# A change to a kernel

A Trainium2 kernel in Tile for eight cores. Each change is traced through the code before it is run; then its result is given, and at the end why.

## The inputs

From the reference program:

~~~python
kernel_name = 'mk_prb_d1_jaxref_r4_b132f3'
~~~

The reference program's inputs, by name, type and shape, before any split over the cores:

~~~text
L0_attn_x: bfloat16 [4, 2048, 256]
L0_attn_Wq: bfloat16 [256, 1024]
L0_attn_bq: bfloat16 [1024]
L0_attn_Wk: bfloat16 [256, 1024]
L0_attn_bk: bfloat16 [1024]
L0_attn_Wv: bfloat16 [256, 1024]
L0_attn_bv: bfloat16 [1024]
L0_attn_Wo: bfloat16 [1024, 256]
L0_attn_bo: bfloat16 [256]
L0_ffn_Wq: bfloat16 [256, 256]
L0_ffn_routers: bfloat16 [255, 256]
L0_ffn_leaf_keys: bfloat16 [256, 256]
L0_ffn_leaf_values: bfloat16 [256, 256]
L0_ffn_Wout_w: bfloat16 [256, 256]
L0_ffn_Wout_b: bfloat16 [256]
~~~

## The kernel

This version passes the check below.

~~~python
import concourse.bass as bass
import concourse.tile as tile
from concourse import mybir
from concourse.libnrt import get_dma_mask_from_physical, logical_to_physical_core_id
BF = mybir.dt.bfloat16
F32 = mybir.dt.float32
ACTF = mybir.ActivationFunctionType
ALU = mybir.AluOpType
EPS_LN = 1e-5
EPS_DEN = 1e-6
NCH = 8
NARM = 128
GROUPS = [(0, 2), (2, 4), (4, 6), (6, 7), (7, 8)]
def input_shard_spec():
    return {"L0_attn_x": (("core_a", "core_b"), "hbm", None)}
def _peer(arm, rank):
    base = arm.logical - arm.logical % 8
    phys = logical_to_physical_core_id(base + rank, arm.node_id_4)
    return phys % 8, arm.pa.rid, get_dma_mask_from_physical(int(arm) % 128, phys)
def kernel(tc, ins, outs):
    nc = tc.nc
    x = ins["L0_attn_x"]
    out = outs[0]
    outv = out.rearrange("b (h c p) f -> (b h) p c f", h=2, c=NCH, p=128)
    row = lambda b: b.rearrange("(o n) -> o n", o=1)
    with (
        tc.sbuf_pool(name="sb", bufs=1) as sb,
        tc.sbuf_pool(name="wk", bufs=3) as wk,
        tc.psum_pool(name="pbig", bufs=3) as pbig,
        tc.psum_pool(name="pt", bufs=2) as pt,
        tc.manual_schedule(),
    ):
        X = sb.tile([128, NCH, 256], BF, name="X")
        xv = x.rearrange("b (c p) f -> p (b c) f", p=128)
        W = {n: sb.tile([128, 2, 1024], BF, name="W" + n) for n in "kvq"}
        R = {n: sb.tile([128, 1024], BF, name="R" + n) for n in "kv"}
        R["q"] = R["k"]
        brow = {n: sb.tile([1, 1024], BF, name="brow" + n) for n in "kv"}
        brow["q"] = brow["k"]
        Wo = sb.tile([128, 8, 256], BF, name="Wo")
        FWq = sb.tile([128, 2, 256], BF, name="FWq")
        RT_n = sb.tile([128, 2, 256], BF, name="RT_n")
        LV = sb.tile([128, 2, 256], BF, name="LV")
        WO2 = sb.tile([128, 2, 256], BF, name="WO2")
        b1 = sb.tile([128, 256], BF, name="b1")
        b2 = sb.tile([128, 256], BF, name="b2")
        ident = sb.tile([128, 128], BF, name="ident")
        mask = sb.tile([128, 2, 4, 128], BF, name="mask")
        neg1 = sb.tile([128, 1], F32, name="neg1")
        epsln = sb.tile([128, 1], F32, name="epsln")
        junk = sb.tile([128, 1], F32, name="junk")
        Rst = sb.tile([128, 8, 65], BF, name="Rst")
        XN = sb.tile([128, NCH, 256], BF, name="XN")
        Vx = sb.tile([128, NCH, 16, 65], BF, name="Vx")
        nc.sync.dma_start(out=X[:, 0:2, :], in_=xv[:, 0:2, :])
        nc.scalar.dma_start(out=X[:, 2:4, :], in_=xv[:, 2:4, :])
        nc.sync.dma_start(out=X[:, 4:6, :], in_=xv[:, 4:6, :])
        nc.scalar.dma_start(out=X[:, 6:8, :], in_=xv[:, 6:8, :])
        nc.vector.memset(neg1[:], -1.0)
        nc.vector.memset(epsln[:], EPS_LN)
        nc.vector.memset(XN[:, :, 0:1], 1.0)
        nc.vector.memset(RT_n[:, 1, :], 0.0)
        nc.scalar.activation(out=junk[:], in_=epsln[:], func=ACTF.Sqrt, bias=epsln[:])
        nc.gpsimd.memset(ident[:], 1.0)
        nc.gpsimd.affine_select(out=ident[:], in_=ident[:], pattern=[[1, 128]], compare_op=ALU.is_equal,
                                fill=0.0, base=0, channel_multiplier=-1)
        kv = lambda w: w.rearrange("(k p) n -> p k n", p=128)
        def load_w(n, eng):
            w, b = ins["L0_attn_W" + n], ins["L0_attn_b" + n]
            eng.dma_start(out=W[n][:], in_=kv(w))
            eng.dma_start(out=R[n][:], in_=w[0:1, :].to_broadcast([128, 1024]))
            eng.dma_start(out=brow[n][:], in_=row(b))
        wkd = ins["L0_attn_Wk"]
        for h in range(2):
            hs = slice(h * 512, (h + 1) * 512)
            nc.sync.dma_start(out=W["k"][:, :, hs], in_=kv(wkd)[:, :, hs])
            nc.sync.dma_start(out=R["k"][:, hs], in_=wkd[0:1, hs].to_broadcast([128, 512]))
            if h == 0:
                nc.sync.dma_start(out=brow["k"][:], in_=row(ins["L0_attn_bk"]))
        nc.gpsimd.memset(Rst[:], 0.0)
        nc.gpsimd.memset(Vx[:, :, :, 64:65], 1.0)
        nc.gpsimd.dma_start(out=FWq[:], in_=kv(ins["L0_ffn_Wq"]))
        rt = ins["L0_ffn_routers"]
        nc.gpsimd.dma_start(out=RT_n[:, 0, :], in_=rt[0:128, :])
        nc.gpsimd.dma_start(out=RT_n[0:127, 1, :], in_=rt[128:255, :])
        load_w("v", nc.sync)
        nc.sync.dma_start(out=LV[:], in_=kv(ins["L0_ffn_leaf_values"]))
        nc.sync.dma_start(out=WO2[:], in_=kv(ins["L0_ffn_Wout_w"]))
        nc.sync.dma_start(out=b1[:], in_=row(ins["L0_attn_bo"]).to_broadcast([128, 256]))
        nc.sync.dma_start(out=b2[:], in_=row(ins["L0_ffn_Wout_b"]).to_broadcast([128, 256]))
        nc.sync.dma_start(out=Wo[:], in_=ins["L0_attn_Wo"].rearrange("(t p) n -> p t n", p=128))
        land = [sb.tile([128, 8, b - a, 256], BF, name=f"land{g}") for g, (a, b) in enumerate(GROUPS)]
        with tc.collective(replica_groups=[list(range(8))],
                           shared_outs=[Rst[:]] + [l[:] for l in land], sems=1 + len(GROUPS)) as cc:
            xnT = sb.tile([128, 2, 1024], BF, name="xnT")
            st6 = sb.tile([128, NCH, 6], F32, name="st6")
            mv = sb.tile([128, NCH, 2], F32, name="mv")
            rs = sb.tile([128, NCH], F32, name="rs")
            def warm(n):
                pw = pbig.tile([128, 2, 512], F32, name="warm", tag="big")
                for i in range(n):
                    nc.tensor.matmul(pw[:, 0, 0:128], lhsT=ident[:], rhs=ident[:], start=True, stop=True)
            def ln_a(h):
                cr = range(4 * h, 4 * h + 4)
                for c in cr:
                    nc.vector.bn_stats(out=st6[:, c, :], in_=X[:, c, :])
                    if c % 4:
                        nc.vector.bn_aggr(out=mv[:, c - 1, :], in_=st6[:, c - 1, :])
                nc.vector.bn_aggr(out=mv[:, 4 * h + 3, :], in_=st6[:, 4 * h + 3, :])
                nc.scalar.activation(out=rs[:, 4 * h:4 * h + 4], in_=mv[:, 4 * h:4 * h + 4, 1], func=ACTF.Sqrt,
                                     bias=epsln[:])
            def ln_b(q):
                c0 = 2 * q
                if q % 2 == 0:
                    nc.vector.reciprocal(rs[:, c0:c0 + 4], rs[:, c0:c0 + 4])
                for c in (c0, c0 + 1):
                    nc.vector.tensor_scalar(out=XN[:, c, 1:256], in0=X[:, c, 1:256], scalar1=mv[:, c, 0:1],
                                            scalar2=rs[:, c:c + 1], op0=ALU.subtract, op1=ALU.mult)
                warm(4)
                ptx = pt.tile([128, 2, 2, 128], BF, name="ptx", tag="pt")
                for ci in range(2):
                    for k in range(2):
                        nc.tensor.transpose(ptx[:, k, ci, :], XN[:, c0 + ci, k * 128:(k + 1) * 128], ident[:])
                dst = xnT[:, :, q * 256:(q + 1) * 256]
                src = ptx[:].rearrange("p k c t -> p k (c t)")
                if q == 3:
                    nc.vector.tensor_copy(dst, src)
                else:
                    nc.scalar.copy(dst, src)
            def prep_w(n, eng, h0=0, h1=1024):
                w = h1 - h0
                eng.tensor_tensor(out=W[n][:, :, h0:h1], in0=W[n][:, :, h0:h1],
                                  in1=R[n][:, h0:h1].unsqueeze(1).to_broadcast([128, 2, w]), op=ALU.subtract)
                (nc.vector if n == "k" else eng).tensor_scalar_add(W[n][0:1, 0, h0:h1], brow[n][:, h0:h1], 0.0 if n == "v" else 1.0)
            fq = sb.tile([128, 2, 256], BF, name="fq")
            f0 = sb.tile([128, 2], F32, name="f0")
            warm(24)
            ln_a(0)
            ln_a(1)
            nc.scalar.activation(out=junk[:], in_=neg1[:], func=ACTF.Exp, bias=neg1[:])
            for q in range(3):
                ln_b(q)
            prep_w("k", nc.gpsimd, 0, 512)
            ln_b(3)
            prep_w("k", nc.gpsimd, 512, 1024)
            load_w("q", nc.sync)
            nc.gpsimd.tensor_copy(f0[:], FWq[:, :, 0])
            for k in range(2):
                nc.gpsimd.tensor_scalar(out=fq[:, k, :], in0=FWq[:, k, :], scalar1=f0[:, k:k + 1], scalar2=None,
                                        op0=ALU.subtract)
            prep_w("v", nc.gpsimd)
            nc.gpsimd.memset(mask[:], 1.0)
            nc.gpsimd.affine_select(out=mask[:], in_=mask[:], pattern=[[0, 2], [0, 4], [1, 128]], compare_op=ALU.is_ge,
                                    fill=0.0, base=0, channel_multiplier=-1)
            bs = sb.tile([128, 256], F32, name="bs")
            nc.gpsimd.tensor_tensor(out=bs[:], in0=b1[:], in1=b2[:], op=ALU.add)
            nc.gpsimd.tensor_scalar_mul(bs[:], bs[:], 1.0 / 256)
            prep_w("q", nc.gpsimd)
            cs = lambda c: slice(c * 128, (c + 1) * 128)
            KT = sb.tile([128, 8, 1024], BF, name="KT")
            QT = sb.tile([128, 8, 1024], BF, name="QT")
            def proj(w, dst, t):
                ps = pbig.tile([128, 2, 512], F32, name="psj", tag="big")
                for half in range(2):
                    for k in range(2):
                        nc.tensor.matmul(ps[:, half, :], lhsT=w[:, k, t * 128:(t + 1) * 128],
                                         rhs=xnT[:, k, half * 512:(half + 1) * 512],
                                         start=(k == 0), stop=(k == 1))
                e = wk.tile([128, 1024], BF, name="e")
                psf = ps[:].rearrange("p a b -> p (a b)")
                nc.scalar.activation(out=e[:], in_=psf, func=ACTF.Exp, bias=neg1[:])
                nc.vector.scalar_tensor_tensor(out=dst[:, t, :], in0=e[:], scalar=1.0, in1=psf,
                                               op0=ALU.min, op1=ALU.max)
            def transpose_w(src, name):
                p = pt.tile([128, 2, 2, 128], BF, name="pw", tag="pt")
                for k in range(2):
                    for m in range(2):
                        nc.tensor.transpose(p[:, k, m, :], src[:, m, k * 128:(k + 1) * 128], ident[:])
                d = sb.tile([128, 2, 256], BF, name=name)
                nc.scalar.copy(d[:], p[:].rearrange("p k m n -> p k (m n)"))
                return d
            G = sb.tile([128, 2, 256], BF, name="G")
            P = sb.tile([128, 2, 256], BF, name="P")
            ff = {}
            def ffn_g1():
                ff["rtT"] = transpose_w(RT_n, "rtT")
            def ffn_g2():
                pg = pt.tile([128, 2, 256], F32, name="pg", tag="pt")
                for cb in range(2):
                    for k in range(2):
                        nc.tensor.matmul(pg[:, cb, :], lhsT=fq[:, k, cb * 128:(cb + 1) * 128], rhs=ff["rtT"][:, k, :],
                                         start=(k == 0), stop=(k == 1))
                nc.scalar.copy(G[:], pg[:])
            def ffn_p1():
                ff["lvT"] = transpose_w(LV, "lvT")
                ff["woT"] = transpose_w(WO2, "woT")
            def ffn_p2():
                pp = pt.tile([128, 2, 256], F32, name="pp", tag="pt")
                for mb in range(2):
                    for k in range(2):
                        nc.tensor.matmul(pp[:, mb, :], lhsT=ff["lvT"][:, k, mb * 128:(mb + 1) * 128],
                                         rhs=ff["woT"][:, k, :], start=(k == 0), stop=(k == 1))
                nc.vector.scalar_tensor_tensor(out=P[:], in0=pp[:], scalar=1.0 / 256,
                                               in1=bs[:].unsqueeze(1).to_broadcast([128, 2, 256]),
                                               op0=ALU.mult, op1=ALU.add)
            T = sb.tile([128, NCH, 256], F32, name="T")
            def gates(cp):
                pz = pt.tile([128, 2, 256], F32, name="pz", tag="pt")
                for ci in range(2):
                    c = 2 * cp + ci
                    for k in range(2):
                        nc.tensor.matmul(pz[:, ci, :], lhsT=xnT[:, k, c * 128:(c + 1) * 128], rhs=G[:, k, :],
                                         start=(k == 0), stop=(k == 1))
                nc.scalar.activation(out=T[:, 2 * cp:2 * cp + 2, :], in_=pz[:], func=ACTF.Tanh, scale=0.5)
            lp = [sb.tile([128, NCH, 1 << l], BF, name=f"lp{l}") for l in range(9)]
            nc.gpsimd.memset(lp[0][:], 1.0)
            def tree(l):
                n = 1 << l
                nv = lp[l + 1][:].rearrange("p c (n two) -> p c n two", two=2)
                nc.vector.scalar_tensor_tensor(out=nv[:, :, :, 1], in0=T[:, :, n - 1:2 * n - 1], scalar=1.0,
                                               in1=lp[l][:], op0=ALU.add, op1=ALU.mult)
                nc.vector.scalar_tensor_tensor(out=nv[:, :, :, 0], in0=lp[l][:], scalar=2.0,
                                               in1=nv[:, :, :, 1], op0=ALU.mult, op1=ALU.subtract)
            lpT = sb.tile([128, 2, 1024], BF, name="lpT")
            def lptr(cp):
                pl = pt.tile([128, 2, 2, 128], BF, name="pl", tag="pt")
                for k in range(2):
                    for ci in range(2):
                        nc.tensor.transpose(pl[:, k, ci, :], lp[8][:, 2 * cp + ci, k * 128:(k + 1) * 128], ident[:])
                nc.scalar.copy(lpT[:, :, cp * 256:(cp + 1) * 256], pl[:].rearrange("p k c t -> p k (c t)"))
            Sb = sb.tile([128, NCH, 8, 65], BF, name="Sb")
            Sf = [sb.tile([128, 8, 65], F32, name=f"Sf{i}") for i in range(2)]
            KTOK = {}
            def ktr(c):
                ptk = pt.tile([128, 8, 128], BF, name="ptk", tag="pt")
                for t in range(8):
                    nc.tensor.transpose(ptk[:, t, :], KT[:, t, cs(c)], ident[:])
                kt = wk.tile([128, 8, 128], BF, name="kt")
                if c < 4:
                    nc.vector.tensor_copy(kt[:], ptk[:])
                else:
                    nc.scalar.copy(kt[:], ptk[:])
                KTOK[c] = kt
            def vproj(c):
                ps = pbig.tile([128, 2, 512], F32, name="psv", tag="big")
                for half in range(2):
                    for k in range(2):
                        nc.tensor.matmul(ps[:, half, :], lhsT=xnT[:, k, cs(c)],
                                         rhs=W["v"][:, k, half * 512:(half + 1) * 512],
                                         start=(k == 0), stop=(k == 1))
                nc.scalar.copy(Vx[:, c, :, 0:64], ps[:].rearrange("p a (h e) -> p (a h) e", e=64))
            def state(c):
                kt = KTOK.pop(c)
                pst = pbig.tile([128, 2, 512], F32, name="pst", tag="big")
                psv_ = pst[:, :, 0:260].rearrange("p a (b e) -> p a b e", e=65)
                for t in range(8):
                    for par in range(2):
                        nc.tensor.matmul(psv_[par * 64:(par + 1) * 64, t // 4, t % 4, :],
                                         lhsT=kt[:, t, par * 64:(par + 1) * 64],
                                         rhs=Vx[:, c, 2 * t + par, :], start=True, stop=True)
                curv = Sf[c % 2][:].rearrange("p (a b) e -> p a b e", a=2)
                prevv = Sf[(c + 1) % 2][:].rearrange("p (a b) e -> p a b e", a=2)
                if c == 0:
                    nc.vector.tensor_copy(curv, psv_)
                else:
                    nc.vector.tensor_tensor(out=curv, in0=psv_, in1=prevv, op=ALU.add)
                nc.gpsimd.tensor_copy(Sb[:, c, :, :], Sf[c % 2][:])
            for t in range(7):
                proj(W["k"], KT, t)
                if t == 4:
                    ffn_g1()
                if t == 5:
                    ffn_p1()
                if t == 6:
                    ffn_g2()
            vproj(0)
            proj(W["k"], KT, 7)
            vproj(1)
            ktr(0)
            tree_at = {2: (0, 1, 2, 3), 3: (4,), 4: (5,), 5: (6,), 6: (7,)}
            for c in range(NCH):
                if c + 2 < NCH:
                    vproj(c + 2)
                if c + 1 < NCH:
                    ktr(c + 1)
                if c in (0, 1):
                    gates(2 * c)
                    gates(2 * c + 1)
                state(c)
                if c == 1:
                    ffn_p2()
                for l in tree_at.get(c, ()):
                    tree(l)
                if 3 <= c < 7:
                    proj(W["q"], QT, c - 3)
            for arm in tc.SwitchCoreId([mybir.EngineType.Pool], n=NARM):
                r = arm.logical % 8
                if r % 2 == 0:
                    pid, rid, m = _peer(arm, r + 1)
                    cc.remote_dma(Rst[:], Sb[:, NCH - 1, :, :], remote_sem=cc.sems[0], pid=pid,
                                  routing_id=rid, dma_engine_mask=m)
                else:
                    src = logical_to_physical_core_id(arm.logical - 1, arm.node_id_4)
                    m = get_dma_mask_from_physical(src, int(arm) % 128)
                    cc.wait_inc(cc.sems[0], bin(m).count("1"), acquire=[Rst[:]])
            SP = sb.tile([128, NCH, 8, 65], BF, name="SP")
            def mk_sp(c):
                if c == 0:
                    nc.vector.tensor_copy(SP[:, 0], Rst[:])
                else:
                    (nc.vector if c < 2 else nc.gpsimd).tensor_tensor(out=SP[:, c], in0=Sb[:, c - 1], in1=Rst[:], op=ALU.add)
            F = sb.tile([128, NCH, 256], BF, name="F")
            AM, ON, OT, PF = {}, {}, {}, {}
            def scores(u):
                c, g = divmod(u, 2)
                pa = pbig.tile([128, 2, 4, 128], F32, name="pa", tag="big")
                for p in range(4):
                    t = 4 * g + p
                    for par in range(2):
                        rows = slice(par * 64, par * 64 + 64)
                        nc.tensor.matmul(pa[:, par, p, :], lhsT=KT[rows, t, cs(c)], rhs=QT[rows, t, cs(c)],
                                         start=True, stop=True)
                am = wk.tile([128, 2, 4, 128], BF, name="am")
                nc.vector.tensor_tensor(out=am[:, 0], in0=pa[:, 0], in1=mask[:, 0], op=ALU.mult)
                nc.scalar.copy(am[:, 1], pa[:, 1])
                nc.gpsimd.affine_select(out=am[:, 1], in_=am[:, 1], pattern=[[0, 4], [1, 128]],
                                        compare_op=ALU.is_ge, fill=0.0, base=0, channel_multiplier=-1)
                AM[u] = am
            def inter(u):
                c, g = divmod(u, 2)
                p_ = pbig.tile([128, 2, 512], F32, name="pn", tag="big")
                v = p_[:, :, 0:260].rearrange("p a (b e) -> p a b e", e=65)
                for p in range(4):
                    t = 4 * g + p
                    for par in range(2):
                        rows = slice(par * 64, par * 64 + 64)
                        nc.tensor.matmul(v[:, par, p, :], lhsT=QT[rows, t, cs(c)], rhs=SP[rows, c, t, :],
                                         start=(p == 0), stop=False)
                return v
            def intra(u, v):
                c, g = divmod(u, 2)
                am = AM.pop(u)
                if g == 0:
                    ON[c] = wk.tile([128, 16, 64], BF, name="On")
                On = ON[c]
                for par in range(2):
                    for p in range(4):
                        t = 4 * g + p
                        nc.tensor.matmul(v[:, par, p, :], lhsT=am[:, par, p, :], rhs=Vx[:, c, 2 * t + par, :],
                                         start=False, stop=(p == 3))
                rden = wk.tile([128, 2, 4], F32, name="rden")
                nc.vector.tensor_scalar_add(rden[:], v[:, :, :, 64], EPS_DEN)
                nc.vector.reciprocal(rden[:], rden[:])
                nc.vector.tensor_tensor(
                    out=On[:, 8 * g:8 * g + 8, :].rearrange("p (b a) e -> p a b e", a=2),
                    in0=v[:, :, :, 0:64], in1=rden[:].unsqueeze(3).to_broadcast([128, 2, 4, 64]), op=ALU.mult)
            def otr(u):
                c, g = divmod(u, 2)
                po = pt.tile([128, 4, 128], BF, name="po", tag="pt")
                Of = ON[c][:].rearrange("p (t a) e -> p t (a e)", a=2)
                for p in range(4):
                    nc.tensor.transpose(po[:, p, :], Of[:, 4 * g + p, :], ident[:])
                ot = wk.tile([128, 4, 128], BF, name="ot")
                if u == 2 * NCH - 1:
                    nc.vector.tensor_copy(ot[:], po[:])
                else:
                    nc.scalar.copy(ot[:], po[:])
                OT[u] = ot
            def outproj(u):
                c, g = divmod(u, 2)
                ot = OT.pop(u)
                if g == 0:
                    PF[c] = pt.tile([128, 256], F32, name="pf", tag="pt")
                pf = PF[c]
                if g == 0:
                    for k in range(2):
                        nc.tensor.matmul(pf[:], lhsT=lpT[:, k, cs(c)], rhs=P[:, k, :], start=(k == 0), stop=False)
                for p in range(4):
                    nc.tensor.matmul(pf[:], lhsT=ot[:, p, :], rhs=Wo[:, 4 * g + p, :], start=False,
                                     stop=(g == 1 and p == 3))
                if g == 1:
                    nc.vector.tensor_tensor(out=F[:, c, :], in0=pf[:], in1=X[:, c, :], op=ALU.add)
                    send(c)
            def send(c):
                for g, (a, b) in enumerate(GROUPS):
                    if b != c + 1:
                        continue
                    for arm in tc.SwitchCoreId([mybir.EngineType.Pool, mybir.EngineType.SP], n=NARM):
                        r = arm.logical % 8
                        if r:
                            pid, rid, m = _peer(arm, 0)
                            cc.remote_dma(land[g][:, r, :, :], F[:, a:b, :], remote_sem=cc.sems[1 + g],
                                          pid=pid, routing_id=rid, dma_engine_mask=m)
                        else:
                            tot = 0
                            for s in range(1, 8):
                                sp = logical_to_physical_core_id(arm.logical + s, arm.node_id_4)
                                tot += bin(get_dma_mask_from_physical(sp, int(arm) % 128)).count("1")
                            nc.sync.dma_start(out=outv[0, :, a:b, :], in_=F[:, a:b, :])
                            cc.wait_inc(cc.sems[1 + g], tot, acquire=[land[g][:]])
                            for d in range(a, b):
                                nc.sync.dma_start(out=outv[1:8, :, d, :].rearrange("s p f -> p s f"),
                                                  in_=land[g][:, 1:8, d - a, :])
            proj(W["q"], QT, 4)
            scores(0)
            proj(W["q"], QT, 5)
            lptr(0)
            proj(W["q"], QT, 6)
            mk_sp(0)
            mk_sp(1)
            proj(W["q"], QT, 7)
            intra(0, inter(0))
            lptr(1)
            scores(1)
            NU = 2 * NCH
            for u in range(1, NU):
                if u >= 2:
                    otr(u - 2)
                if u + 1 < NU:
                    scores(u + 1)
                if u // 2 + 2 < NCH and (u % 2 == 0 or u == 1):
                    mk_sp(u // 2 + 2)
                intra(u, inter(u))
                if u >= 2:
                    outproj(u - 2)
                if u in (1, 2):
                    lptr(u + 1)
            otr(NU - 2)
            otr(NU - 1)
            outproj(NU - 2)
            outproj(NU - 1)
~~~

## The check

Each version is built for the chip and then run in the instruction-level simulator with its race detector on. The run must end, and the outputs must be finite and agree with the reference within bounds. A version can fail by a data race, a semaphore race, a deadlock, NaN or inf, wrong values, a read of memory that it has not written, or a refusal by the build. The simulator fills memory that was never written with NaN and refuses most reads of bytes that still belong to an earlier tile. Tile gives a tile its slot at its first write; tiles of one tag take their slots in the order in which the code first writes them, while other ready work may be reordered; a deadlock over slots is found when the kernel is built. The race detector takes semaphore waits and drains, with what follows from them, as order. Queue order serves between TensorE's matmuls and transposes, except in the row-tile case below; on another engine it does not order a compute instruction's write after an earlier compute instruction's read, whatever the distance. It also counts as data races, when nothing orders them, two engines on one PSUM bank and 32-partition quadrant, reads included; two matmuls from different row tiles of one tiling mode into one bank and quadrant; and two Pool instructions in which different Q7 cores both read or both write the same 16 partitions, the cores being counted from each operand's start partition. A wait on an engine's compute instruction covers its earlier compute instructions. Most reads of SBUF or PSUM bytes last written under another tensor's name are refused, padding included.

## Change 1, to the kernel above

~~~diff
--- before.py
+++ after.py
@@ -116,14 +116,16 @@
                 for c in (c0, c0 + 1):
                     nc.vector.tensor_scalar(out=XN[:, c, 1:256], in0=X[:, c, 1:256], scalar1=mv[:, c, 0:1],
                                             scalar2=rs[:, c:c + 1], op0=ALU.subtract, op1=ALU.mult)
-                warm(4)
-                ptx = pt.tile([128, 2, 2, 128], BF, name="ptx", tag="pt")
+                if q < 2:
+                    ptx = pbig.tile([128, 2, 2, 128], BF, name="ptx", tag="big")
+                else:
+                    ptx = pt.tile([128, 2, 2, 128], BF, name="ptx", tag="pt")
                 for ci in range(2):
                     for k in range(2):
                         nc.tensor.transpose(ptx[:, k, ci, :], XN[:, c0 + ci, k * 128:(k + 1) * 128], ident[:])
                 dst = xnT[:, :, q * 256:(q + 1) * 256]
                 src = ptx[:].rearrange("p k c t -> p k (c t)")
-                if q == 3:
+                if q % 2:
                     nc.vector.tensor_copy(dst, src)
                 else:
                     nc.scalar.copy(dst, src)
@@ -140,7 +142,8 @@
             nc.scalar.activation(out=junk[:], in_=neg1[:], func=ACTF.Exp, bias=neg1[:])
             for q in range(3):
                 ln_b(q)
-            prep_w("k", nc.gpsimd, 0, 512)
+                if q == 1:
+                    prep_w("k", nc.gpsimd, 0, 512)
             ln_b(3)
             prep_w("k", nc.gpsimd, 512, 1024)
             load_w("q", nc.sync)
@@ -205,7 +208,7 @@
                                                op0=ALU.mult, op1=ALU.add)
             T = sb.tile([128, NCH, 256], F32, name="T")
             def gates(cp):
-                pz = pt.tile([128, 2, 256], F32, name="pz", tag="pt")
+                pz = pbig.tile([128, 2, 256], F32, name="pz", tag="big")
                 for ci in range(2):
                     c = 2 * cp + ci
                     for k in range(2):
@@ -216,10 +219,11 @@
             nc.gpsimd.memset(lp[0][:], 1.0)
             def tree(l):
                 n = 1 << l
+                eng = nc.gpsimd if l == 7 else nc.vector
                 nv = lp[l + 1][:].rearrange("p c (n two) -> p c n two", two=2)
-                nc.vector.scalar_tensor_tensor(out=nv[:, :, :, 1], in0=T[:, :, n - 1:2 * n - 1], scalar=1.0,
+                eng.scalar_tensor_tensor(out=nv[:, :, :, 1], in0=T[:, :, n - 1:2 * n - 1], scalar=1.0,
                                                in1=lp[l][:], op0=ALU.add, op1=ALU.mult)
-                nc.vector.scalar_tensor_tensor(out=nv[:, :, :, 0], in0=lp[l][:], scalar=2.0,
+                eng.scalar_tensor_tensor(out=nv[:, :, :, 0], in0=lp[l][:], scalar=2.0,
                                                in1=nv[:, :, :, 1], op0=ALU.mult, op1=ALU.subtract)
             lpT = sb.tile([128, 2, 1024], BF, name="lpT")
             def lptr(cp):
@@ -236,7 +240,7 @@
                 for t in range(8):
                     nc.tensor.transpose(ptk[:, t, :], KT[:, t, cs(c)], ident[:])
                 kt = wk.tile([128, 8, 128], BF, name="kt")
-                if c < 4:
+                if c < 2 or c >= 5:
                     nc.vector.tensor_copy(kt[:], ptk[:])
                 else:
                     nc.scalar.copy(kt[:], ptk[:])
@@ -258,13 +262,14 @@
                         nc.tensor.matmul(psv_[par * 64:(par + 1) * 64, t // 4, t % 4, :],
                                          lhsT=kt[:, t, par * 64:(par + 1) * 64],
                                          rhs=Vx[:, c, 2 * t + par, :], start=True, stop=True)
-                curv = Sf[c % 2][:].rearrange("p (a b) e -> p a b e", a=2)
+                curv = (Sf[c % 2][:] if c < NCH - 1 else Sb[:, c]).rearrange("p (a b) e -> p a b e", a=2)
                 prevv = Sf[(c + 1) % 2][:].rearrange("p (a b) e -> p a b e", a=2)
                 if c == 0:
                     nc.vector.tensor_copy(curv, psv_)
                 else:
                     nc.vector.tensor_tensor(out=curv, in0=psv_, in1=prevv, op=ALU.add)
-                nc.gpsimd.tensor_copy(Sb[:, c, :, :], Sf[c % 2][:])
+                if c < NCH - 1:
+                    nc.gpsimd.tensor_copy(Sb[:, c, :, :], Sf[c % 2][:])
             for t in range(7):
                 proj(W["k"], KT, t)
                 if t == 4:
@@ -277,7 +282,7 @@
             proj(W["k"], KT, 7)
             vproj(1)
             ktr(0)
-            tree_at = {2: (0, 1, 2, 3), 3: (4,), 4: (5,), 5: (6,), 6: (7,)}
+            tree_at = {2: (0, 1, 2, 3, 4), 3: (5, 6, 7)}
             for c in range(NCH):
                 if c + 2 < NCH:
                     vproj(c + 2)
@@ -291,8 +296,8 @@
                     ffn_p2()
                 for l in tree_at.get(c, ()):
                     tree(l)
-                if 3 <= c < 7:
-                    proj(W["q"], QT, c - 3)
+                if 2 <= c:
+                    proj(W["q"], QT, c - 2)
             for arm in tc.SwitchCoreId([mybir.EngineType.Pool], n=NARM):
                 r = arm.logical % 8
                 if r % 2 == 0:
@@ -401,16 +406,14 @@
                             for d in range(a, b):
                                 nc.sync.dma_start(out=outv[1:8, :, d, :].rearrange("s p f -> p s f"),
                                                   in_=land[g][:, 1:8, d - a, :])
-            proj(W["q"], QT, 4)
+            proj(W["q"], QT, 6)
             scores(0)
-            proj(W["q"], QT, 5)
+            proj(W["q"], QT, 7)
             lptr(0)
-            proj(W["q"], QT, 6)
+            lptr(1)
             mk_sp(0)
             mk_sp(1)
-            proj(W["q"], QT, 7)
             intra(0, inter(0))
-            lptr(1)
             scores(1)
             NU = 2 * NCH
             for u in range(1, NU):
~~~

### Trace

1. The diff by hunk.
 - `ln_b`: `warm(4)` goes. `ptx` for q = 0, 1 moves from tag "pt" to tag "big" (`pbig`, 3 slots). The evacuation is on Vector for q = 1, 3 and on Scalar for q = 0, 2.
 - `prep_w("k", nc.gpsimd, 0, 512)` moves up, after `ln_b(1)`.
 - `gates`: `pz` moves to tag "big".
 - `tree(7)` moves to `nc.gpsimd`, touching `T`, `lp[7]` and `lp[8]`.
 - `ktr`: the `kt` copy is on Vector for c = 0, 1, 5, 6, 7 and on Scalar for c = 2, 3, 4.
 - `state(7)`: Vector writes `Sb[:, 7]` directly, and the Pool copy is skipped.
 - `tree_at` becomes c = 2: levels 0–4, c = 3: levels 5–7.
 - Q projections start at c = 2.
 - The tail is reordered: projections 6 and 7, and `lptr(1)` before `intra(0)`.

2. PSUM sizes. The largest "big" tile is `[128, 2, 512]` F32, 4096 bytes, so three slots take 6 banks. "pt" has `ptk` at 8·128·2 = 2048 bytes, so two slots take 2 banks. The total is 8 of 8. The new "big" tenants are `ptx` at 2·2·128·2 = 1024 bytes and `pz` at 2·256·4 = 2048 bytes. Neither raises a slot's size. No SBUF tile is added.

3. `ptx` in "big". The tiles in order are `warm` (24 matmuls, never read), ptx q = 0, ptx q = 1, then the first `psj`. The three slots hold the first three, and `psj` for t = 0 takes the one that `warm` leaves. Could a later `psj` land on a ptx not yet evacuated? Its writer waits for the release, which follows `nc.scalar.copy(dst, src)` or `nc.vector.tensor_copy(dst, src)`. Both copies stand directly after the transposes. Each transpose writes 128 contiguous bf16 from an even offset, so the 4-byte pairing of a PE transpose is harmless, and the four fill 1024 bytes. The copy reads exactly those.

4. Stale written-bits. The Trainium skill's PSUM page says a matmul with `first_mm` clears the bits of its bank and quadrants. Every later "big" group opens a bank with `start`: `psj` by `start=(k == 0)`, `inter` by `start=(p == 0)` per bank `par`. Nothing accumulates on the transpose's bytes.

5. Does anything need the deleted `warm(4)`? Its `pw` is read nowhere, and it held a slot only. `ident` is still made by Pool and awaited by the transposes themselves. Closed.

6. Moved `prep_w`. Pool subtracts `R["k"][:, 0:512]` from `W["k"]`; Vector then writes `W["k"][0:1, 0, 0:512]` from `brow["k"]`. The DMAs for these are issued before the collective opens: W half 0, R half 0 and brow in the h = 0 trip. Vector now waits on Pool between `ln_b(1)` and `ln_b(2)`. Does Pool's work there wait on a later Vector instruction? Its inputs are only DMA-written tiles, so no cycle. `load_w("q", ...)`, which overwrites `R["k"]` and `brow["k"]` under their alias, still stands after both k halves.

7. `pz` in "big", first trips. At c = 0: `vproj(2)`, `gates(0)`, `gates(1)`, `state(0)` take four successive "big" tiles over three slots. `pst` must wait for psv(2)'s copy on Scalar, which precedes the Tanh calls on that queue and needs PE work already issued. At c = 1 the same with `vproj(3)`, `gates(2)`, `gates(3)`, `state(1)`. At c = 5: `vproj(7)`, `state(5)`, `psj` t = 3; the latter has readers on Scalar and then Vector, both after its matmuls. No reader stands behind a writer that needs its slot. Within `pz`, ci = 0 ends both k steps before ci = 1's `start` clears the bank, and the first sum's data stays.

8. `tree`. The gates run at c = 0 (cp 0, 1) and c = 1 (cp 2, 3), so `T` is whole before c = 2. Levels 0–4 fill `lp[1]`..`lp[5]`; at c = 3 levels 5 and 6 fill `lp[6]`, `lp[7]` on Vector, then 7 on Pool fills `lp[8]`.

9. Is Pool allowed these operands? `T[:, :, 127:255]` is [128, 8, 128] F32 in SBUF, `lp[7]` is [128, 8, 128] bf16 in SBUF, and the output is a stride-2 bf16 half of `lp[8]` in SBUF. No PSUM operand occurs, so the ban on Pool in PSUM is not met. The Trainium skill does not say outright whether the scalar-tensor-tensor form runs on Pool; Pool already does `tensor_tensor` and two-operand `tensor_scalar` work here. This remains a small open risk.

10. Pool against itself in `tree(7)`. The second instruction reads `nv[:, :, :, 1]`, which the first wrote. The Trainium skill's GPSIMD page says consecutive Pool instructions do not bar one core from another, but all operands start at partition 0 and span 128, so core k touches 16k..16k+15 in both. The read after write is seen by Tile, which sets the wait. The second writes only even elements, which the first neither reads nor writes. `lptr` on PE reads `lp[8]` through a tracked cross-engine wait.

11. Does Pool's longer queue close a cycle? Its order is Sb copy 3, `tree(7)`, Sb copies 4, 5, 6, switch. `tree(7)` needs Vector's level 6, issued before `state(4)`. Vector at `state(5)` writes `Sf[1]` after Pool's copy 3, and at `state(6)` writes `Sf[0]` after copy 4, behind `tree(7)`, whose inputs are already due. Every wait points back in program order.

12. `ktr`. `kt` has 3 slots; c = 0 and c = 3 share one, with Vector then Scalar as writers. The Scalar write waits for PE's reads in `state(0)`, and those followed the Vector write. The `ptk` bank is read by one engine per chunk, so two readers never meet there.

13. `state(7)`. `curv` is `Sb[:, 7]`, [128, 8, 65], viewed as [128, 2, 4, 65], which matches `psv_` and `prevv`. `prevv` is `Sf[0]`, F32, written at c = 6. The sum is rounded once to bf16, as the separate copy did. It has one PSUM input, and this is an elementwise add, not a reduction.

14. Who reads `Sb[:, 7]`? `mk_sp(c)` reads `Sb[:, c - 1]`, at most index 6. The only reader is `cc.remote_dma(Rst[:], Sb[:, NCH - 1, :, :], ...)` under a Pool-only switch. Its producer is now Vector, so Pool needs a cross-engine wait. The operand is passed under its own tile name, and `send` has the same relation: `F` is written on Vector and read by a remote DMA in a switch on Pool and SP. Tile tracks it. Receive counts on `cc.sems[0]` are untouched.

15. Q projections. c = 2..7 give t = 0..5; the tail adds 6 and 7, so each of eight is done once. `W["q"]` is prepared on Pool before any Sb copy. `scores(0)` and `inter(0)` need t = 0..3; `scores(1)` needs 4..7 and follows `proj(..., 7)`.

16. Tail. `lptr(0)` and `lptr(1)` take the two "pt" slots, each copied on Scalar at once. Then `lptr(2)` is at u = 1 and `lptr(3)` at u = 2. `outproj` for c = 4 first comes at u = 10, after all of `lpT`. `mk_sp(0)` and `mk_sp(1)` still precede `inter(0)`, and `mk_sp(2)`, `mk_sp(3)` follow at u = 1, 2.

17. Weighing. Slots, order and values close everywhere. The riskiest new access is the remote DMA's read of the Vector-written `Sb[:, 7]`, closed by the tracked operand in `cc.remote_dma(Rst[:], Sb[:, NCH - 1, :, :], ...)`. The remaining doubt is a build refusal of the Pool instruction in `tree(7)`, for which no printed rule speaks. The forecast is a pass.

Verdict before the run: it passes the check (chance of passing: 82 in 100).

### Result

The version was refused by the build.

~~~text
ValueError: I-600: Engine Pool is invalid for TensorScalarPtr instruction. Must be DVE. A scalar_tensor_tensor runs only on the Vector engine (DVE), and the compiler refuses the program. Use nc.vector.scalar_tensor_tensor
~~~

## Trying a fix

Step 9 left this open as its small build risk. The message settles it: I-600 refuses engine Pool for the TensorScalarPtr instruction of `eng.scalar_tensor_tensor`, which Pool gets through `eng = nc.gpsimd if l == 7 else nc.vector`. Level 7 can stay on Pool with `tensor_scalar` and `tensor_tensor` forms.

~~~diff
--- before.py
+++ after.py
@@ -220,9 +220,16 @@
             def tree(l):
                 n = 1 << l
-                eng = nc.gpsimd if l == 7 else nc.vector
                 nv = lp[l + 1][:].rearrange("p c (n two) -> p c n two", two=2)
-                eng.scalar_tensor_tensor(out=nv[:, :, :, 1], in0=T[:, :, n - 1:2 * n - 1], scalar=1.0,
+                if l == 7:
+                    tl = T[:, :, n - 1:2 * n - 1]
+                    nc.gpsimd.tensor_scalar_add(tl, tl, 1.0)
+                    nc.gpsimd.tensor_tensor(out=nv[:, :, :, 1], in0=tl, in1=lp[l][:], op=ALU.mult)
+                    nc.gpsimd.tensor_scalar_mul(nv[:, :, :, 0], lp[l][:], 2.0)
+                    nc.gpsimd.tensor_tensor(out=nv[:, :, :, 0], in0=nv[:, :, :, 0], in1=nv[:, :, :, 1],
+                                            op=ALU.subtract)
+                    return
+                nc.vector.scalar_tensor_tensor(out=nv[:, :, :, 1], in0=T[:, :, n - 1:2 * n - 1], scalar=1.0,
                                                in1=lp[l][:], op0=ALU.add, op1=ALU.mult)
-                eng.scalar_tensor_tensor(out=nv[:, :, :, 0], in0=lp[l][:], scalar=2.0,
+                nc.vector.scalar_tensor_tensor(out=nv[:, :, :, 0], in0=lp[l][:], scalar=2.0,
                                                in1=nv[:, :, :, 1], op0=ALU.mult, op1=ALU.subtract)
             lpT = sb.tile([128, 2, 1024], BF, name="lpT")
~~~

Level 7 now uses forms that Pool already runs here. Columns 127 to 254 of `T` have no other reader, so the in-place add harms nothing and needs no new tile. Doubling in bf16 is exact, so the rounding stays the same. All operands start at partition 0. The risks are the F32 by bf16 product on Pool and a fault elsewhere in the change that the refusal hid; both look small. Chance of passing: 85 in 100.

The patched version passed the check.

The run confirms that the build accepts the rewritten level 7 and that its outputs stay within bounds; the patched version was not run on a chip. The patch cures the fault for the check and keeps level 7 on Pool, in four instructions where the change had two. It gives up no part of the change: columns 127 to 254 of `T` no longer hold the bare Tanh, but nothing reads them later. No second place needs mending.

## Why change 1 failed

The deciding rule is the message's own: "A scalar_tensor_tensor runs only on the Vector engine (DVE)". The refusal follows from engine and instruction alone; shapes and memories play no part. Before the change both updates in `tree` were written as `nc.vector.scalar_tensor_tensor` for every level, which protected them.

On a chip. The build refuses this version, so no program exists and nothing reaches a chip.

The trace in hindsight. Step 9 is where it went wrong. It put the right question, whether Pool may run the form, and left it as "a small open risk" on the ground that Pool already does `tensor_tensor` and two-operand `tensor_scalar` work. Those are different instructions. The printed kernel gave a hint: every `scalar_tensor_tensor` in it, in `proj`, `ffn_p2` and `tree`, is on `nc.vector`, while Pool's compute instructions are only tensor_tensor, tensor_scalar forms, copies, memsets and affine_select. That is a sign, not proof; the rule itself comes from the message.

Step 17 then ranked the remote DMA's read of `Sb[:, 7]` as the riskiest access, although the only doubt it left open was the one from step 9, and it forecast a pass over that doubt. The patched version leaves that read unchanged and passes.

To carry over. When a change moves an instruction to another engine, check that this very instruction is allowed there; `tensor_tensor` on Pool does not vouch for `scalar_tensor_tensor`, which the build accepts on Vector only.
